# A change to a kernel

A Trainium2 kernel in raw Bass. Each change is traced through the code before it is run; then its result is given, and at the end why.

## The inputs

The reference program's inputs, by name, type and shape:

~~~text
x: float32 [6250, 256]
src: int32 [200000]
dst: int32 [200000]
edge_attr_3: float32 [200000, 3]
L0_gnn_W: float32 [256, 256]
L0_gnn_a_src: float32 [8, 32]
L0_gnn_a_dst: float32 [8, 32]
L0_gnn_edge_W: float32 [256, 3]
L0_gnn_edge_b: float32 [256]
L0_gnn_bias: float32 [256]
L0_ffn_Wr: float32 [256, 8]
L0_ffn_br: float32 [8]
L0_ffn_W1: float32 [8, 256, 512]
L0_ffn_b1: float32 [8, 512]
L0_ffn_W2: float32 [8, 512, 256]
L0_ffn_b2: float32 [8, 256]
L0_ffn_gamma: float32 [256]
L0_ffn_beta: float32 [256]
~~~

## The kernel

This version passes the check below. Parts that the changes do not touch are left out, as marked.

~~~python
from contextlib import ExitStack
import concourse.bass as bass
from concourse import mybir
F32, BF16, I32, U32 = mybir.dt.float32, mybir.dt.bfloat16, mybir.dt.int32, mybir.dt.uint32
ALU, ACT, AX = mybir.AluOpType, mybir.ActivationFunctionType, mybir.AxisListType
P = 128
N, E = 6250, 200000
D, H, HD = 256, 8, 32
EF = 3
FF, NX, TOPK = 512, 8, 2
LN_EPS = 1e-5
CAPACITY = float(-(-N * 5 // (4 * NX)))
BIG = 1e30
ALL_ONES = -1
TILES = -(-N // P)
NT = TILES + TILES % 2
LASTROWS = N - (TILES - 1) * P
NODE_RING = 4
X_PIECES = 4
W = 4
SLOTS = P * W
Q = 16 // W
PAIRS = W // 2
EPP = -(-E // P)
PADS = P * EPP - E
ROWS_MAX = N + E // W + -(-PADS // W)
BLOCKS = -(-ROWS_MAX // P) // Q * Q + (Q if (-(-ROWS_MAX // P)) % Q else 0)
STEPS = BLOCKS // Q
GROUPS = -(-BLOCKS // P)
UNIT = 256
HALVES = SLOTS // UNIT
SUBS = 3
SUB = EPP // SUBS
assert SUB * SUBS == EPP and SLOTS == HALVES * UNIT and W == 2 * PAIRS
ROW = D + H
TABROW = D + 2 * H
DUMMY = TILES * P
SCRATCH = DUMMY
REC = 2 + EF + 1
# ... lines 40 to 42 left out
PLANES = 1 + EF
NOWHERE = float(1 << 23)
KA = 3 * EF
KE = 3 * (KA + 1)
ITEMS = 2 * BLOCKS
ITILES = -(-ITEMS // P)
# ... lines 49 to 56 left out
def merge_moments(nc, dve, stats, halves, moments, made, rows=(0, NT), before=0):
# ... lines 58 to 69 left out
class Scope(ExitStack):
# ... lines 71 to 73 left out
    def sb(self, name, shape, dt=F32):
        return self.enter_context(self.nc.sbuf_tensor(name, shape, dt))
    def ps(self, name, shape, dt=F32):
        return self.enter_context(self.nc.psum_tensor(name, shape, dt))
    def sem(self, name):
        return self.enter_context(self.nc.semaphore(name))
def store_table(nc, scr, b0, n, flags, places, stored):
    block = bass.ds(b0, n) if not isinstance(b0, int) else slice(b0, b0 + n)
    nc.sync.dma_start(scr["block_flags"][block, :, :], flags[0:n, :].unsqueeze(1).broadcast_to([n, H, P])).then_inc(stored, 16)
    nc.sync.dma_start(scr["block_places"][block, :], places[0:n, :]).then_inc(stored, 16)
def store_attrs(nc, scr, b0, n, parts, stored):
    block = bass.ds(b0, n) if not isinstance(b0, int) else slice(b0, b0 + n)
    nc.sync.dma_start(scr["block_attr"].rearrange("c (b s) -> b c s", s=SLOTS)[block, :, :], parts[0:n, :, :]).then_inc(stored, 16)
class Chain:
    def __init__(self, engine, sem, first=0):
        self.engine, self.sem, self.first, self.n = engine, sem, first, 0
# ... lines 90 to 92 left out
    def wait(self):
        if self.n:
            self.engine.wait_ge(self.sem, self.first + self.n)
def by_unit(v):
    return v.rearrange("p (u s) -> p u s", u=HALVES)
def move_words(nc, x, j, held, to, moved):
# ... lines 99 to 101 left out
    x.wait()
    x.link(nc.vector.scalar_tensor_tensor(to, moved, ALL_ONES, held, ALU.bitwise_xor, ALU.bitwise_and))
    x.wait()
# ... lines 105 to 112 left out
def make_rows_of(nc, x, words, base, base_mod, t, ro, flags, item, last_ok, apart, row_id):
    x.wait()
# ... lines 115 to 117 left out
    near, ok, place, new = t["near"][:, :], t["ok"][:, :], t["place"][:, :], t["new"][:, :]
    x.link(nc.vector.scalar_tensor_tensor(apart, words.rearrange("p (r k) -> p k r", k=W), float(1 << VALID_AT),
                                          row_id.unsqueeze(1).broadcast_to([P, W, P]), ALU.is_lt, ALU.mult))
    x.wait()
# ... lines 122 to 124 left out
    x.wait()
    x.link(nc.vector.tensor_scalar(near, near, base_mod, None, ALU.subtract))
    x.wait()
    x.link(nc.vector.tensor_scalar(near, near, P - 1, None, ALU.bitwise_and))
    x.wait()
    x.link(nc.vector.scalar_tensor_tensor(place, near, 1.0, ok, ALU.add, ALU.mult))
    x.wait()
# ... lines 132 to 135 left out
    x.wait()
# ... lines 137 to 139 left out
def round_attrs(nc, x, i, attrs, parts):
    x.wait()
    x.link(nc.vector.tensor_copy(part_of(parts, i), attrs))
def leave_attrs(nc, x, i, attrs, parts):
    x.wait()
    x.link(nc.vector.tensor_tensor(attrs, attrs, part_of(parts, i), ALU.subtract))
def prologue(nc, a, scr, keep):
    with Scope(nc) as m:
        x_all = keep["x1"]
        ids_in = m.sb("ids_in", [P, 2, EPP + 1], I32)
# ... lines 150 to 156 stand in the diff
        prefix = m.sb("prefix", [P, 1])
        corner = m.sb("corner", [P, SUBS, P])
        unit_at = m.sb("unit_at", [P, GROUPS, HALVES])
# ... lines 160 to 162 left out
        sub_i = m.sb("sub_i", [P, GROUPS * HALVES], I32)
# ... lines 164 to 172 left out
        ro = keep["ro"]
# ... lines 174 to 184 left out
        xn = m.sb("xn", [P, 2, D])
        xnT = m.sb("xnT", [P, 2, 2, P])
        w_nat = m.sb("w_nat", [P, 2, D])
        w_ext = m.sb("w_ext", [P, 2, TABROW])
# ... lines 189 to 201 stand in the diff
        compared = work[:, 1, :].bitcast(BF16)[:, 0:GROUPS * HALVES * SUBS * P]
        way, keeps, far_way = work[:, 0, 0:SLOTS], work[:, 0, SLOTS:2 * SLOTS].bitcast(I32), work[:, 0, 2 * SLOTS:3 * SLOTS].bitcast(I32)
        turned, moved = (work[:, 1, i * SLOTS:(i + 1) * SLOTS].bitcast(I32) for i in range(2))
        small = {n: work[:, 1, 2 * SLOTS + i * P:2 * SLOTS + (i + 1) * P] for i, n in enumerate(("near", "ok", "place", "new"))}
        small["near"] = small["near"].bitcast(I32)
        planes = work[:, 2:4, :].rearrange("p i e -> p (i e)")[:, 0:PLANES * SLOTS].rearrange("p (f s) -> p f s", f=PLANES)
        parts = ids_in[:, :, :].rearrange("p i e -> p (i e)").bitcast(BF16)[:, 0:KA * SLOTS].rearrange("p (f s) -> p f s", f=KA)
        subs = attr[:, 0:GROUPS * HALVES * SUB].rearrange("p (c e) -> p c e", c=GROUPS * HALVES)
        words = rec[:, :, :].rearrange("p e w -> p (e w)")
        run = SLOTS * REC
        in_words = EPP * REC // run
        assert in_words + 1 == GROUPS and run <= EPP * EF
        runs = [(words[:, g * run:(g + 1) * run] if g < in_words else attr[:, 0:run]).rearrange("p (e w) -> p e w", w=REC) for g in range(GROUPS)]
        rec_i = rec[:, :, :].bitcast(I32)
        assert 3 * SLOTS <= EPP and PLANES * SLOTS <= 2 * EPP and 4 * P <= SLOTS and KA * SLOTS <= 4 * EPP and GROUPS * HALVES * SUBS * P <= 2 * EPP and GROUPS * HALVES * SUB <= EPP * EF
        names = """pads dst_loaded src_loaded attr_loaded w_loaded zeros_made consts_made ident_made table last_up
# ... lines 218 to 224 stand in the diff
        s_runs = [keep["pool_dma"][f"runs{i}"] for i in range(GROUPS)]
        s_stored = [m.sem(f"s_node_stored{i}") for i in range(NODE_RING)]
        s_x = [m.sem(f"s_x_loaded{i}") for i in range(X_PIECES)]
# ... lines 228 to 234 stand in the diff
                step(t, t, 0)
            turns = last_step // NODE_RING
            with engine.Fori(0, turns - 1) as i:
                for u in range(NODE_RING):
                    step(i * NODE_RING + NODE_RING + u, u, i + 1)
            for t in range(turns * NODE_RING, last_step):
                step(t, t % NODE_RING, t // NODE_RING)
# ... lines 242 to 244 left out
        def _(sp):
            most, whole, rest = (P - 1) // 16 * 16, P - 1, EPP - PADS
# ... lines 247 to 251 left out
            sp.dma_start(dst_i[0:1, 1:EPP + 1], ids[0:EPP].rearrange("(p e) -> p e", p=1)).then_inc(s["dst_loaded"], 16)
            sp.dma_start(dst_i[whole:P, 0:rest + 1], ids[whole * EPP - 1:E].rearrange("(p e) -> p e", p=1)).then_inc(s["dst_loaded"], 16)
            for p0, p1 in ((0, most), (most, whole)):
                sp.dma_start(src_i[p0:p1, :], a["src"][p0 * EPP:p1 * EPP].rearrange("(p e) -> p e", e=EPP)).then_inc(s["src_loaded"], 16)
            sp.dma_start(src_i[whole:P, 0:rest], a["src"][whole * EPP:E].rearrange("(p e) -> p e", p=1)).then_inc(s["src_loaded"], 16)
            for p0, p1 in ((0, most), (most, whole)):
                sp.dma_start(attr[p0:p1, :], flat[p0 * EPP * EF:p1 * EPP * EF].rearrange("(p e) -> p e", p=p1 - p0)).then_inc(s["attr_loaded"], 16)
            sp.dma_start(attr[whole:P, 0:rest * EF], flat[whole * EPP * EF:E * EF].rearrange("(p e) -> p e", p=1)).then_inc(s["attr_loaded"], 16)
# ... lines 260 to 264 left out
            sp.dma_start(keep["item_row"][:, 0:D], a["gnn_bias"].partition_broadcast(P)).then_inc(s["bias_loaded"], 16)
            sp.wait_ge(s["table"], SLOT_AT)
            sp.dma_start(scr["slots"].rearrange("(p s) e -> p (s e)", s=SUBS), slot).then_inc(s["slots_stored"], 16)
            sp.wait_ge(s["rec_pad_made"], 1)
            sp.dma_start(scr["records"][P * EPP:P * EPP + UNIT, :].rearrange("(p e) w -> p (e w)", p=P), rec_pad[:, :]).then_inc(s["rec_stored"], 16)
            sp.wait_ge(s["attr_copied"], 1)
            sp.wait_ge(s["rec_filled"], 3)
            sp.dma_start(scr["records"][0:P * EPP, :].rearrange("(p e) w -> p (e w)", p=P), words).then_inc(s["rec_stored"], 16)
            sp.wait_ge(s["dummy_made"], 4)
            sp.dma_start(scr["sums"][OUTSCR:SUM_ROWS, :].rearrange("(t p) n -> p t n", p=P),
                         zero[:, :].unsqueeze(1).broadcast_to([P, ITILES, ROW])).then_inc(s["dummy_stored"], 16)
            sp.dma_start(scr["rows"][DUMMY:DUMMY + P, :], dummy[:, :]).then_inc(s["dummy_stored"], 16)
            def store(t, b):
                sp.wait_ge(s["rows_made"], t + 1)
                to = block_of(scr["rows"].rearrange("(t p) n -> t p n", p=P), t)
                sp.dma_start(to[:, :], out_rows[:, b, :]).then_inc(s_stored[b], 16)
            node_loop(nc.sync, lambda: None, lambda t, b, turn: store(t, b), NT - 1)
            sp.wait_ge(s["rows_out"], 1)
# ... lines 283 to 291 left out
        def _(pool):
# ... lines 293 to 313 left out
            nc.gpsimd.iota(keep["even_i"][:, :], pattern=[[0, 1]], base=1, channel_multiplier=1).then_inc(s["merge_consts"], 1)
            nc.gpsimd.iota(keep["lane_i"][:, :], pattern=[[0, 1]], base=0, channel_multiplier=1).then_inc(s["merge_consts"], 1)
            nc.gpsimd.iota(keep["own"][:, :], pattern=[[P, ITILES]], base=OUTSCR, channel_multiplier=1,
                           allow_small_or_imprecise_dtypes=True).then_inc(s["merge_consts"], 1)
            nc.gpsimd.iota(keep["tile_at"][:, :], pattern=[[1, NT]], base=0, channel_multiplier=0,
                           allow_small_or_imprecise_dtypes=True).then_inc(s["merge_consts"], 1)
            nc.gpsimd.iota(keep["node_id"][:, :], pattern=[[Q * P, NT]], base=0, channel_multiplier=Q,
                           allow_small_or_imprecise_dtypes=True).then_inc(s["merge_consts"], 1)
            nc.gpsimd.iota(keep["after_p"][:, :], pattern=[[0, 1]], base=1, channel_multiplier=1,
                           allow_small_or_imprecise_dtypes=True).then_inc(s["merge_consts"], 1)
            nc.gpsimd.memset(keep["before"][:, :], 1.0).then_inc(s["merge_consts"], 1)
            nc.gpsimd.memset(keep["later"][:, :], 1.0).then_inc(s["merge_consts"], 1)
            pool.wait_ge(s["merge_consts"], 8)
            nc.gpsimd.affine_select(out=keep["before"][:, :], in_=keep["before"][:, :], compare_op=ALU.is_gt, fill=0.0, base=0,
                                    pattern=[[1, NT]], channel_multiplier=-1).then_inc(s["merge_consts"], 1)
            nc.gpsimd.affine_select(out=keep["later"][:, :], in_=keep["later"][:, :], compare_op=ALU.is_gt, fill=0.0, base=0,
                                    pattern=[[1, ITILES]], channel_multiplier=-1).then_inc(s["merge_consts"], 1)
# ... lines 331 to 334 left out
            pool.dma_start(enc_f[KA:KA + 1, :], a["edge_b"].rearrange("(o n) -> o n", o=1)).then_inc(s["enc_loaded"], 16)
# ... lines 336 to 338 left out
            for c in range(GROUPS * HALVES):
                pool.indirect_dma_start(subs[:, c, :], None, scr["slots"],
                                        bass.IndirectOffsetOnAxis(ap=sub_i[:, c:c + 1], axis=0)).then_inc(s_subs, 16)
# ... lines 342 to 347 left out
            for j in range(3):
                pool.dma_start(keep["expander"][KA * j:KA * (j + 1), :], enc_p[0:KA, j, :]).then_inc(s["enc_moved"], 16)
                pool.dma_start(keep["expander"][3 * KA + j:3 * KA + j + 1, :], enc_p[KA:KA + 1, j, :]).then_inc(s["enc_moved"], 16)
# ... lines 351 to 354 left out
            for g in range(GROUPS):
                pool.wait_ge(s_runs[g], 16 * HALVES)
                to = planes[:, 1:, :] if g == 0 else keep["planes"][:, g - 1, 1:, :]
# ... lines 358 to 363 stand in the diff
            pe.wait_ge(s["ident_made"], 2)
            for i in range(2):
                for o in range(2):
                    last = nc.tensor.transpose(p_w[:, (2 * i + o) * P:(2 * i + o + 1) * P],
                                               w_nat[:, o, i * P:(i + 1) * P], keep["ident"][:, :])
# ... lines 369 to 375 left out
            for n, (col, made) in enumerate(((t1, FIRST_LAST_AT), (t1, ROW_LAST_AT))):
                pe.wait_ge(s["table"], made)
                nc.tensor.transpose(p_last, col[:, EPP - 1:EPP], keep["ident"][:, :]).then_inc(s["last_up"], 1)
                pe.wait_ge(s["table"], made + 1)
                nc.tensor.transpose(p_carry, carry_row[0:1, n, 0:P], keep["ident"][0:1, 0:1]).then_inc(s["last_down"], 1)
# ... lines 381 to 384 left out
            def transpose_tile(t, b):
                pe.wait_ge(s["xn_made"], t + 1)
                if not early(t, 2):
                    pe.wait_ge(s["xT_moved"], t - 1)
                for i in range(2):
                    last = nc.tensor.transpose(p_xT[b][:, i, :], xn[:, b, i * P:(i + 1) * P], keep["ident"][:, :])
                last.then_inc(s["xT_made"], 1)
            def project_tile(t, b):
                pe.wait_ge(s["xT_moved"], t + 1)
                if not early(t, 2):
                    pe.wait_ge(s["rows_made"], t - 1)
                for i in range(2):
                    last = nc.tensor.matmul(p_h[b][:, :], xnT[:, b, i, :], w_ext[:, i, :], start=(i == 0), stop=(i == 1))
# ... lines 398 to 401 left out
                project_tile(0, 0)
            def step(t, b, turn):
                transpose_tile(t + 2, b % 2)
# ... lines 405 to 410 stand in the diff
            last.then_inc(s["base_up"], 1)
        @block.scalar
        def _(act):
# ... lines 414 to 419 left out
            nc.scalar.copy(rec[:, :, 2:2 + EF], attr[:, :].rearrange("p (e f) -> p e f", f=EF)).then_inc(s["attr_copied"], 1)
            act.wait_ge(s["dst_loaded"], 64)
            nc.scalar.copy(rec[:, :, 2 + EF], dst_i[:, 1:EPP + 1]).then_inc(s["rec_filled"], 1)
            act.wait_ge(s["table"], SLOT_AT)
            nc.scalar.copy(rec[:, :, 0], slot).then_inc(s["rec_filled"], 1)
# ... lines 425 to 439 left out
            def move_transposed(t, b):
# ... lines 441 to 443 left out
                nc.scalar.copy(xnT[:, b, :, :], p_xT[b][:, :, :]).then_inc(s["xT_moved"], 1)
            def make_rows(t, b, stored):
                act.wait_ge(s["h_made"], t + 1)
                if not early(t, NODE_RING):
                    act.wait_ge(s_stored[b], stored * 16)
                nc.scalar.copy(out_rows[:, b, :], p_h[b % 2][:, :]).then_inc(s["rows_made"], 1)
# ... lines 450 to 467 left out
        def _(dve):
# ... lines 469 to 520 left out
                nc.vector.tensor_scalar(corner[:, i, :], keep["ident"][:, :], slot[:, i * SUB:i * SUB + 1], None, ALU.mult).then_inc(s["corner_made"], 1)
# ... lines 522 to 568 left out
            def make_words(x, g, to):
                far = float(g * P * SLOTS)
                dve.wait_ge(s_runs[g], 16 * HALVES)
                x.wait()
                x.link(nc.vector.scalar_tensor_tensor(way, runs[g][:, :, 0], far, slot_at[:, :, :].rearrange("p u s -> p (u s)"),
                                                      ALU.subtract, ALU.subtract))
                x.wait()
                nc.vector.tensor_scalar(keeps, way, float(UNIT - 1), float(ALL_ONES), ALU.is_le, ALU.mult)
                x.link(nc.vector.tensor_scalar(far_way, way, float(UNIT - 1), float(UNIT), ALU.min, ALU.add))
                x.wait()
                x.link(nc.vector.scalar_tensor_tensor(to, far_way, WAY_AT, runs[g].bitcast(I32)[:, :, 1], ALU.logical_shift_left, ALU.bitwise_or))
                x.wait()
                x.link(nc.vector.tensor_tensor(to, to, keeps, ALU.bitwise_and))
# ... lines 582 to 599 left out
            dve.wait_ge(s["attrs_out"], 1)
            for j in reversed(range(WAY_BITS)):
                move_words(nc, x, j, held, to, moved[:, :])
                move_attrs(nc, x, j, planes[:, 1:, :], moved[:, :])
                held, to = to, held
                if j == WAY_BITS - 2:
                    find_bases()
            make_rows_of(nc, x, held, base[:, 0:1], base_mod[:, 0:1], small, ro, flags, keep["item"][:, 0, 1:2], keep["last_ok"][:, 0:1],
# ... lines 608 to 622 stand in the diff
            dve.wait_ge(s["base_moved"], 1)
FIRST_LAST_AT, ROW_LAST_AT, SLOT_AT = 3, 11, 15
RING = 2
# ... lines 626 to 644 left out
    return Step(k).of(k // RING, k % RING)
def edge_loop(nc, a, scr, keep):
    with Scope(nc) as m:
# ... lines 648 to 663 stand in the diff
        below = m.sb("below", [P, Q, W, H])
        weighted = m.sb("weighted", [P, Q, W, ROW])
        sums = m.sb("sums", [P, RING, Q, ROW])
# ... lines 667 to 672 left out
        item_i = m.sb("item_i", [P, GROUPS, 2], I32)
        last_new = m.sb("last_new", [P, GROUPS])
        lane = m.sb("lane", [P, 1])
        sum_row_at = m.sb("sum_row_at", [P, GROUPS])
# ... lines 677 to 687 stand in the diff
        p_pick = m.ps("p_pick", [P, 512])
        p_turn = m.ps("p_turn", [P, 512])
        p_sum = [m.ps(f"p_sum{i}", [P, 512]) for i in range(2)]
        p_near = p_pick[:, 0:TABROW]
        p_rowT, p_back = p_turn[0:Q * H, 0:P], p_turn[:, 2 * P:2 * P + Q * H]
        p_weight = p_turn[:, 3 * P:3 * P + Q * W * H].rearrange("p (q k h) -> p q k h", q=Q, k=W)
        assert Q * W * H <= P
# ... lines 695 to 720 left out
        p_chain = [one[:, :, :].rearrange("p j n -> p (j n)")[:, 0:ROW] for one in p_enc[2:4]]
        p_gain, p_past, p_at = p_pick[:, 0:GROUPS], p_pick[0:NT, P:2 * P + 1], p_pick[:, 3 * P:3 * P + NT]
        last_n = ITEMS - (ITILES - 1) * P
        item_rows = lambda t: P if t < ITILES - 1 else last_n
        blocks_in = lambda g: min(P, BLOCKS - g * P)
        s_attr = [m.sem(f"s_attr_loaded{i}") for i in range(RING)]
# ... lines 727 to 742 stand in the diff
        turn = P // Q
        rest = STEPS - RING - 2 - (GROUPS - 1) * turn
        assert rest > 2 and turn % RING == 0
        def base_of(engine, q, b):
            col = keep["base_i"][0:1, q.s * Q + b:q.s * Q + b + 1] if isinstance(q.s, int) else keep["base_i"][0:1, bass.ds(q.s * Q + b, 1)]
            return engine.value_load(col, min_val=0, max_val=SCRATCH)
        @block.sync
        def _(sp):
            def load_attr(q):
# ... lines 752 to 755 left out
                for j in range(3):
                    sp.dma_start(attrT[KA * j:KA * (j + 1), q.par, :, :].rearrange("c q e -> c (q e)"), v).then_inc(s_attr[q.par], 16)
            def load_flags(q):
                if q.since(RING):
                    sp.wait_ge(s["tops"], q.prev().s)
                rows = scr["block_flags"].rearrange("(n q) h r -> n (q h) r", q=Q)
                sp.dma_start(flags[:, q.par, 0:P], block_of(rows, q.s)).then_inc(s_flags[q.par], 16)
            def load_places(q):
                if q.since(RING):
                    sp.wait_ge(s["picked"], Q * q.prev().s)
                rows = scr["block_places"].rearrange("(n q) r -> n (q r)", q=Q)
                v = rows[q.s:q.s + 1, :] if isinstance(q.s, int) else rows[bass.ds(q.s, 1), :]
                sp.dma_start(hotT[:, q.par, :, :].rearrange("p q r -> p (q r)"), v.broadcast_to([P, Q * P])).then_inc(s_places[q.par], 16)
            def load_windows(q):
                for b in range(Q):
# ... lines 771 to 773 left out
                    sp.dma_start(win[:, q.par, b, :], scr["rows"][bass.ds(node, P), :]).then_inc(s_win[q.par], 16)
            def store(q):
                sp.wait_ge(s["sums"], Q * q.s + Q)
                rows = scr["sums"][0:BLOCKS * P, :].rearrange("(n p q) e -> n p (q e)", q=Q, p=P)
                sp.dma_start(rows[q.s, :, :], sums[:, q.par, :, :].rearrange("p q e -> p (q e)")).then_inc(s_stored[q.par], 16)
# ... lines 779 to 783 left out
            def body(q):
# ... lines 785 to 787 left out
            def store_group(i, n):
                b0 = i * P + P
                sp.wait_ge(s["rows_out"], i + 1)
# ... lines 791 to 797 left out
            def items_in():
# ... lines 799 to 801 left out
                sp.dma_start(keep["item_row"][:, 0:ITEMS], flat_items[0:ITEMS].partition_broadcast(P)).then_inc(keep["items_loaded"], 16)
# ... lines 803 to 805 left out
            def last():
                store(straight(STEPS - 3))
                sp.wait_ge(s["tops_kept"], STEPS)
# ... lines 809 to 813 left out
                rows = scr["sums"][0:BLOCKS * P, :].rearrange("(n p q) e -> n p (q e)", q=Q, p=P)
                for b0, b1 in ((0, Q - 1), (Q - 1, Q)):
                    sp.wait_ge(s["sums"], Q * q.s + b1)
                    sp.dma_start(rows[q.s, :, b0 * ROW:b1 * ROW], sums[:, q.par, b0:b1, :].rearrange("p q e -> p (q e)")).then_inc(s["last_stored"], 16)
                for one in s_stored:
                    sp.wait_ge(one, 16 * (STEPS // RING - (1 if one is s_stored[q.par] else 0)))
# ... lines 820 to 841 left out
            for k in range(RING + (GROUPS - 1) * turn, STEPS - 2):
                body(straight(k))
# ... lines 844 to 847 left out
            last()
        @block.gpsimd
        def _(pool):
# ... lines 851 to 857 stand in the diff
                    if q.since(RING):
                        pool.wait_ge(s["weighted"], Q * q.prev().prev().s + b + 1)
                        nc.gpsimd.sem_inc(s["waited_by_pool"], 1)
                    if b or q.since(1):
                        pool.wait_ge(s["near"], Q * q.s + b)
                        nc.gpsimd.sem_inc(s["waited_by_pool"], 1)
                    for k in range(W):
                        pool.indirect_dma_start(src[:, q.par, b, k, :], None, scr["rows"],
                                                bass.IndirectOffsetOnAxis(ap=row_src[:, group % 2, k, at_block:at_block + 1], axis=0)
                                                ).then_inc(s_src[q.par][b], 16)
            def last():
# ... lines 869 to 873 left out
                for one in s_stored:
                    pool.wait_ge(one, 16 * early_steps // RING)
                for t in range(ITILES - 1):
                    pool.indirect_dma_start(keep["parts"][:, t, :], None, scr["sums"][0:early_steps * Q * P, :],
                                            bass.IndirectOffsetOnAxis(ap=keep["item_of"][:, t:t + 1], axis=0)).then_inc(parts_in, 16)
                q = straight(STEPS - 1)
                for one in s_stored:
                    pool.wait_ge(one, 16 * (STEPS // RING - (1 if one is s_stored[q.par] else 0)))
                pool.wait_ge(s["last_stored"], 32)
                t = ITILES - 1
                pool.indirect_dma_start(item_parts[0:last_n, t, :], None, scr["sums"],
                                        bass.IndirectOffsetOnAxis(ap=keep["item_of"][0:last_n, t:t + 1], axis=0)).then_inc(last_part_in, 16)
# ... lines 886 to 888 left out
                for t in range(ITILES):
                    n = item_rows(t)
                    pool.wait_ge(s["whole"], t + 1)
                    pool.indirect_dma_start(scr["sums"], bass.IndirectOffsetOnAxis(ap=keep["to"][0:n, t:t + 1], axis=0),
# ... lines 893 to 899 stand in the diff
                n = q.s * Q + b
                some = b or q.since(1)
                if b == 0:
# ... lines 903 to 911 left out
                if some:
                    pe.wait_ge(s["near"], n)
# ... lines 914 to 917 left out
            def turn_rows(q):
                if q.since(1):
                    pe.wait_ge(s["below"], q.s)
                nc.tensor.transpose(p_rowT, row_top[:, :, :].rearrange("p q h -> p (q h)"), keep["ident"][:, :]).then_inc(s["rowT"], 1)
            def turn_back(q):
                pe.wait_ge(s["tops"], q.s + 1)
                nc.tensor.sem_inc(s["waited_by_pe"], 1)
                nc.tensor.transpose(p_back, tops[:, q.par, :], keep["ident"][0:Q * H, 0:Q * H]).then_inc(s["back"], 1)
            def add_up(q, b):
# ... lines 927 to 931 left out
                if b > 1 or q.since(1):
                    pe.wait_ge(s["sums"], n - 1)
                for k in range(W):
# ... lines 935 to 944 stand in the diff
                group, u = divmod(q.s - RING, turn)
                pe.wait_ge(s["row_top"], q.s + 1)
                if 0 <= group < GROUPS - 1 and 0 <= u - TURNED_AT <= W:
                    turn_table(group + 1, u - TURNED_AT)
# ... lines 949 to 964 left out
            def count_blocks():
                pe.wait_ge(s["merge"], MERGE_READY)
                pe.wait_ge(s["near"], Q * STEPS)
# ... lines 968 to 976 left out
            def merge_items():
                pe.wait_ge(s["scale"], 1)
                for t in range(ITILES):
                    n = item_rows(t)
                    nc.tensor.transpose(p_scales[0:n, t, :], scale[:, t * P:t * P + n], keep["ident"][0:H, 0:H]).then_inc(s["scaled_up"], 1)
# ... lines 982 to 986 left out
                for t in range(ITILES):
# ... lines 988 to 998 left out
                        nc.tensor.matmul(p_past[:, P:P + 1], keep["before"][:, :], past[:, P - 1:P], start=True, stop=True).then_inc(s["carry"], 1)
                    if t == 4:
                        pe.wait_ge(s["at_made"], 1)
                        nc.tensor.transpose(p_at, sum_row, keep["ident"][0:NT, 0:NT]).then_inc(s["at_up"], 1)
            def last():
                body(straight(STEPS - 2), 1)
                count_blocks()
                q = straight(STEPS - 1)
# ... lines 1007 to 1009 left out
                add_up(q.prev(), 3)
                turn_back(q)
# ... lines 1012 to 1019 stand in the diff
            steps(body, last)
        @block.scalar
        def _(act):
# ... lines 1023 to 1030 stand in the diff
                act.wait_ge(s["apart"], n + 1)
                if q.since(RING):
                    act.wait_ge(s["summed"], Q * q.prev().prev().s + b + 1)
                nc.scalar.activation(hot[:, q.par, b, :], apart[:, :], ACT.Relu, scale=-1.0, bias=1.0).then_inc(s["hot"], 1)
# ... lines 1035 to 1040 left out
            def move_near(q, b):
                n = q.s * Q + b
                act.wait_ge(s["picked"], n + 1)
                if q.since(RING):
                    before = q.prev()
                    act.wait_ge(s["full"], before.s)
                    act.wait_ge(s["prod"], PAIRS * (Q * (before.s - 1) + b + 1))
                nc.scalar.copy(near[:, q.par, b, :], p_near).then_inc(s["near"], 1)
            def weights(q):
# ... lines 1050 to 1054 left out
                nc.scalar.activation(weighted[:, :, :, D:ROW].rearrange("p q k h -> p (q k) h"), of, ACT.Exp).then_inc(s["own_weight"], 1)
# ... lines 1056 to 1059 left out
            def move_sums(q, b):
                n = q.s * Q + b
                act.wait_ge(s["summed"], n + 1)
                if q.since(RING):
                    act.wait_ge(s_stored[q.par], 16 * q.turn)
                nc.scalar.copy(sums[:, q.par, b, :], p_sum[b % 2][:, 0:ROW]).then_inc(s["sums"], 1)
            def body(q, ahead=2):
# ... lines 1067 to 1107 left out
        def _(dve):
# ... lines 1109 to 1121 left out
            def scores(q):
# ... lines 1123 to 1126 left out
                nc.vector.tensor_tensor(flat(raw[:, :, :, :]), flat(dots[:, q.par, :, :, :]), flat(src[:, q.par, :, :, D:ROW]), ALU.add).then_inc(s["raw"], 1)
# ... lines 1128 to 1131 left out
                one = lambda v: v[:, :, :, :].rearrange("p q k h -> p (q k h)")
                nc.vector.scalar_tensor_tensor(one(score), one(full), 0.2, one(full), ALU.mult, ALU.max).then_inc(s["score"], 1)
# ... lines 1134 to 1160 left out
            def body(q, ahead=True):
# ... lines 1162 to 1203 left out
                nc.vector.tensor_tensor(own_end[:, :], last_node, keep["ident"][0:ITILES - 1, 0:ITILES - 1], ALU.mult).then_inc(s["merge"], 1)
# ... lines 1205 to 1212 left out
            def merge_together():
                for t in range(ITILES):
                    rows = P if t < ITILES - 1 else ITEMS - t * P
# ... lines 1216 to 1253 left out
            def scale_part(t):
# ... lines 1255 to 1257 left out
                nc.vector.tensor_tensor(item_parts[0:n, t, D:ROW], item_parts[0:n, t, D:ROW], scales[0:n, t, :], ALU.mult).then_inc(s["made"], 1)
            def scale_parts():
# ... lines 1260 to 1273 left out
                nc.vector.tensor_tensor_scan(past, sum_row, keep["before"][:, 0:1].broadcast_to([NT, P]), 0.0, ALU.add, ALU.add).then_inc(s["past"], 1)
                dve.wait_ge(s["carry"], 1)
                nc.vector.tensor_scalar(sum_row, past, p_past[:, P:P + 1], None, ALU.add).then_inc(s["at_made"], 1)
                dve.wait_ge(s["at_up"], 1)
# ... lines 1278 to 1284 stand in the diff
                attrs, words = keep["planes"][:, i, 1:PLANES, :], keep["planes"][:, i, 0, :].bitcast(I32)
                group = lambda v: v[:, i + 1:i + 2]
                if k == 0:
# ... lines 1288 to 1294 left out
                elif k == 2 * WAY_BITS:
# ... lines 1296 to 1299 left out
                    x.wait()
                    nc.vector.memset(last_new[:, 0:1], 0.0).then_inc(s["rows_out"], 1)
                elif k <= 2 * WAY_BITS + 5:
                    part, left = divmod(k - 2 * WAY_BITS - 1, 2)
                    (leave_attrs if left else round_attrs)(nc, x, part, attrs, parts)
                    if part == 2:
                        x.wait()
# ... lines 1307 to 1310 left out
            def add_bias(t):
                nc.vector.tensor_tensor(keep["x1"][:, t, :], keep["x1"][:, t, :], keep["item_row"][:, 0:D], ALU.add).then_inc(s["biased"], 1)
            y = Chain(dve, s["item"])
            def begin_items():
# ... lines 1315 to 1317 left out
                y.wait()
                y.link(nc.vector.tensor_copy(lane[:, :], keep["lane_i"][:, :]))
                y.wait()
                y.link(nc.vector.scalar_tensor_tensor(sum_row_at[:, :], lane[:, 0:1].broadcast_to([P, GROUPS]), 1.0 - P, keep["row_at"][:, :],
                                                      ALU.mult, ALU.add))
                y.wait()
                nc.vector.tensor_copy(item_i[:, :, 0], sum_row_at[:, :]).then_inc(s["items_made"], 1)
            def make_items():
                y.wait()
                y.link(nc.vector.tensor_tensor(last_new[:, :], item[:, :, 1], item[:, :, 0], ALU.not_equal))
                y.link(nc.vector.tensor_tensor(item_to[:, :], item[:, :, 1], item[:, :, 0], ALU.subtract))
                y.wait()
                y.link(nc.vector.tensor_tensor(last_new[:, :], last_new[:, :], last_ok[:, :], ALU.mult))
                y.wait()
                y.link(nc.vector.tensor_tensor(item_to[:, :], item_to[:, :], last_new[:, :], ALU.mult))
                y.link(nc.vector.tensor_tensor(item[:, :, 1], item[:, :, 1], keep["block_f"][:, :], ALU.add))
                y.wait()
                y.link(nc.vector.scalar_tensor_tensor(item_to[:, :], item_to[:, :], float(Q), sum_row_at[:, :], ALU.mult, ALU.add))
                y.link(nc.vector.tensor_tensor(item[:, :, 1], item[:, :, 1], last_ok[:, :], ALU.mult))
                y.wait()
# ... lines 1338 to 1350 left out
                place_gains()
                scale_parts()
            nc.vector.memset(flags[:, :, :], 0.0).then_inc(s["zeros_set"], 1)
# ... lines 1354 to 1361 stand in the diff
                body(straight(k))
            for i in range(GROUPS - 1):
                for u in range(turn):
                    body(straight(RING + i * turn + u))
# ... lines 1366 to 1368 left out
            for k in range(RING + (GROUPS - 1) * turn, STEPS - 2):
# ... lines 1370 to 1388 left out
def epilogue(nc, a, scr, keep, out):
# ... lines 1390 to 1396 left out
    with Scope(nc) as m:
# ... lines 1398 to 1440 left out
        block = m.enter_context(nc.Block())
# ... lines 1442 to 1465 left out
        def _(pool):
# ... lines 1467 to 1472 left out
            for g, (t0, t1) in enumerate(firsts):
                for t in range(t0, min(t1, TILES)):
                    rows = P if t < TILES - 1 else LASTROWS
# ... lines 1476 to 1489 left out
        def _(pe):
            def turn(t, b):
                rows = P if t < TILES - 1 else LASTROWS
# ... lines 1493 to 1496 left out
                    last = nc.tensor.transpose(p_turned[b][:, i, :], moe[:, t, i * P:(i + 1) * P], keep["ident"][:, :])
# ... lines 1498 to 1506 left out
                last = nc.tensor.transpose(p_up[1][:, i:i + 1], mean_row[0:1, i * P:(i + 1) * P], keep["ident"][0:1, 0:1])
# ... lines 1508 to 1751 left out
def build(nc, a, out):
    def dram(name, shape, dt=F32):
        return nc.dram_tensor("t_" + name, shape, dt, kind="Internal").ap()
    scr = dict(rows=dram("node_rows", (NT * P, TABROW)), slots=dram("edge_slots", (P * SUBS, SUB)),
               records=dram("edge_records", (P * EPP + UNIT, REC)), block_flags=dram("block_flags", (GROUPS * P, H, P)), block_places=dram("block_places", (GROUPS * P, P)), block_attr=dram("block_attr", (KA, GROUPS * P * SLOTS), BF16),
               items=dram("items", (GROUPS * P, 2)), item_of=dram("item_of", (GROUPS * P, 2), I32), sums=dram("block_sums", (SUM_ROWS, ROW)))
    with Scope(nc) as m:
        pool_dma = {n: m.sem("s_pool_" + n) for n in ("enc_loaded", "enc_moved", "subs", *(f"runs{g}" for g in range(GROUPS)), "parts", "last_part")}
        acc_loaded = [m.sem(f"s_acc_loaded{g}") for g in range(5)]
# ... lines 1761 to 1763 left out
def edge_part(nc, a, scr, whole):
    with Scope(nc) as m:
        keep = dict(
            whole, node_at=m.sb("node_at", [P, P]), expander=m.sb("expander", [KE, D], BF16),
            base_i=m.sb("base_i", [1, BLOCKS], I32), tops=m.sb("block_tops", [Q * H, STEPS, 2]),
            base_mod=m.sb("base_mod", [P, GROUPS]), base_tile=m.sb("base_tile", [P, GROUPS]),
            item_row=m.sb("item_row", [P, ITILES * P]), item_col=m.sb("item_col", [P, ITILES]), item_next=m.sb("item_next", [P, ITILES]),
            item_of=m.sb("item_of_in", [P, ITILES], I32), items_loaded=m.sem("s_items_loaded"),
            even_i=m.sb("item_even_i", [P, 1], I32), lane_i=m.sb("lane_i", [P, 1], I32), own=m.sb("item_own", [P, ITILES]), tile_at=m.sb("tile_at", [P, NT]),
            node_id=m.sb("node_id", [P, NT]), before=m.sb("before", [NT, NT]), later=m.sb("later", [ITILES - 1, ITILES]),
# ... lines 1774 to 1781 stand in the diff
            at_[0] += n
            assert at_[0] <= (GROUPS - 1) * PLANES * SLOTS
            return flat[0:rows, at_[0] - n:at_[0]]
# ... lines 1785 to 1806 left out
~~~

## The check

Each version is built for the chip and then run in the instruction-level simulator with its race detector on. The run must end, and the outputs must be finite and agree with the reference within bounds. A version can fail by a data race, a semaphore race, a deadlock, NaN or inf, wrong values, a read of memory that it has not written, or a refusal by the build. The simulator fills memory that was never written with NaN and refuses most reads of bytes that still belong to an earlier tile.

## Change 1, to the kernel above

~~~diff
--- before.py
+++ after.py
@@ -150,7 +150,7 @@
         dst_i, src_i = ids_in[:, 0, :], ids_in[:, 1, 0:EPP]
         attr = m.sb("attr", [P, EPP * EF])
         work = m.sb("work", [P, 4, EPP])
-        rec = m.sb("rec", [P, EPP, REC])
+        rec = keep["area"][:, :].rearrange("p (e w) -> p e w", w=REC)
         rec_pad = m.sb("rec_pad", [P, UNIT * REC // P])
         carry_row = m.sb("carry_row", [1, 2, P + 1])
         carry = m.sb("carry", [P, 2])
@@ -189,13 +189,14 @@
         a_diag = m.sb("a_diag", [P, 2, 2, H])
         a_col = m.sb("a_col", [P, 2, 2])
         out_rows = m.sb("out_rows", [P, NODE_RING, TABROW])
-        enc_f = m.sb("enc_f", [KA + 1, D])
-        enc_left = m.sb("enc_left", [KA + 1, D])
-        enc_p = m.sb("enc_p", [KA + 1, 3, D], BF16)
+        enc_f, enc_left = (keep["row_src"][0:KA + 1, 1, i * 2:i * 2 + 2, :].rearrange("p k r -> p (k r)").bitcast(F32) for i in range(2))
+        enc_p = keep["item_row"][0:KA + 1, D:D + 3 * D // 2].bitcast(BF16).rearrange("p (j n) -> p j n", j=3)
         p_xT = [m.ps(f"p_xT{i}", [P, 2, P]) for i in range(2)]
         p_h = [m.ps(f"p_h{i}", [P, TABROW]) for i in range(2)]
         p_w = m.ps("p_w", [P, 512])
         p_small = m.ps("p_small", [P, 512])
+        p_row = [*(one[:, 0, :] for one in p_xT), *(one[:, 0:P] for one in p_h), p_small[:, 0:P]]
+        assert len(p_row) == W + 1
         p_v, p_last, p_carry = p_small[:, 0:4 * H], p_small[0:1, 64:64 + P], p_small[:, 256:257]
         p_corner = p_w[:, 0:SUBS * P].rearrange("p (s q) -> p s q", s=SUBS)
         npos, t1, t2, slot = (work[:, i, :] for i in range(4))
@@ -218,7 +219,7 @@
             last_down attr_copied rec_filled rec_stored slots_stored rec_pad_made corner_made cornered subs_at counted diag_made wT_made v_made wext_made stats_made moments_made
             std_made rstd_made shift_made xn_made xT_made xT_moved h_made rows_made enc_split run_at
             attrs_out based moved attr_made rows_out table_stored base_up base_moved
-            dummy_made dummy_stored bias_loaded merge_consts""".split()
+            dummy_made dummy_stored bias_loaded merge_consts rows_up rows_turned""".split()
         s = {n: m.sem("s_" + n) for n in names}
         s.update({n: keep["pool_dma"][n] for n in ("enc_loaded", "enc_moved")})
         s_subs = keep["pool_dma"]["subs"]
@@ -228,7 +229,7 @@
         keep["spent"] += [*(s[n] for n in names), *s_stored, *s_x]
         piece = (TILES - 1) // X_PIECES
         assert piece * X_PIECES == TILES - 1 and piece % 4 == 0
-        block = m.enter_context(nc.Block())
+        block = m.enter_context(nc.Block(no_gpsimd_drain=True))
         def node_loop(engine, first, step, last_step):
             first()
             for t in range(NODE_RING):
@@ -358,6 +359,15 @@
                 nc.gpsimd.tensor_copy(to, runs[g][:, :, 2:2 + EF].rearrange("p s f -> p f s")).then_inc(s["attrs_out"], 1)
             pool.wait_ge(s["enc_moved"], 96)
             pool.wait_ge(s["merge_consts"], 10)
+            for b in range(NODE_RING):
+                pool.wait_ge(s_stored[b], 16 * len(range(b, NT - 1, NODE_RING)))
+            pool.wait_ge(s["dummy_stored"], 32)
+            pool.wait_ge(s["attrs_out"], GROUPS)
+            pool.wait_ge(s["rows_turned"], W + 1)
+            for b in range(Q):
+                for k in range(W):
+                    pool.indirect_dma_start(keep["src"][:, 0, b, k, :], None, scr["rows"],
+                                            bass.IndirectOffsetOnAxis(ap=keep["row_src"][:, 0, k, b:b + 1], axis=0)).then_inc(keep["s_src"][0][b], 16)
         @block.tensor
         def _(pe):
             pe.wait_ge(s["w_loaded"], 80)
@@ -405,6 +415,11 @@
                 project_tile(t + 1, 1 - b % 2)
             node_loop(nc.tensor, first, step, NT - 2)
             project_tile(NT - 1, (NT - 1) % 2)
+            pe.wait_ge(s["rows_out"], 1)
+            pe.wait_ge(s["xT_moved"], NT)
+            pe.wait_ge(s["rows_made"], NT)
+            for k in range(W + 1):
+                nc.tensor.transpose(p_row[k], ro[:, k, :], keep["ident"][:, :]).then_inc(s["rows_up"], 1)
             pe.wait_ge(s["based"], 1)
             for g in range(GROUPS):
                 last = nc.tensor.transpose(p_w[0:1, g * P:(g + 1) * P], base[:, g:g + 1], keep["ident"][:, :])
@@ -608,15 +623,18 @@
                          moved[:, :].bitcast(F32).rearrange("p (k r) -> p k r", k=W), keep["node_at"][:, :])
             x.wait()
             nc.vector.memset(firsts[:, 0, 0:1], 0.0).then_inc(s["rows_out"], 1)
+            for g in range(1, GROUPS):
+                make_words(x, g, keep["planes"].bitcast(I32)[:, g - 1, 0, :])
             for i in range(3):
                 round_attrs(nc, x, i, planes[:, 1:, :], parts)
                 if i < 2:
                     leave_attrs(nc, x, i, planes[:, 1:, :], parts)
             x.wait()
             nc.vector.memset(firsts[:, 0, 1:2], 0.0).then_inc(s["attr_made"], 1)
-            for g in range(1, GROUPS):
-                make_words(x, g, keep["planes"].bitcast(I32)[:, g - 1, 0, :])
-            x.wait()
+            for k in range(W + 1):
+                dve.wait_ge(s["rows_up"], k + 1)
+                turned_to = keep["row_src"][:, 0, k, :] if k < W else keep["row_near"][:, 0, :]
+                nc.vector.tensor_copy(turned_to, p_row[k]).then_inc(s["rows_turned"], 1)
             dve.wait_ge(s["attrs_out"], GROUPS)
             dve.wait_ge(s["base_up"], 1)
             nc.vector.tensor_copy(keep["base_i"][:, :], p_w[0:1, 0:BLOCKS]).then_inc(s["base_moved"], 1)
@@ -648,16 +666,14 @@
         attrT = m.sb("attrT", [KE, RING, Q, SLOTS], BF16)
         flags = m.sb("flags_in", [Q * H, RING, P + 1])
         win = m.sb("win", [P, RING, Q, TABROW])
-        src = m.sb("src_in", [P, RING, Q, W, TABROW])
-        apart = m.sb("apart", [P, P])
+        src = keep["src"]
+        apart = keep["rest"][:, 0:P]
         hot = m.sb("hot", [P, RING, Q, P])
         hotT = m.sb("hotT", [P, RING, Q, P])
         near = m.sb("near", [P, RING, Q, TABROW])
         prod = m.sb("prod", [P, W, D])
         dots = m.sb("dots", [P, RING, Q, W, H])
-        raw = m.sb("raw", [P, Q, W, H])
-        full = m.sb("full", [P, Q, W, H])
-        score = m.sb("score", [P, Q, W, H])
+        raw, full, score = (keep["rest"][:, i * P:(i + 1) * P].rearrange("p (q k h) -> p q k h", q=Q, k=W) for i in (1, 2, 3))
         row_top = m.sb("row_top", [P, Q, H])
         run = m.sb("run", [Q * H, P])
         tops = m.sb("tops", [Q * H, 2, P])
@@ -677,11 +693,11 @@
         turned = m.sb("l_words_turned", [P, SLOTS], I32)
         moved = m.sb("l_moved", [P, SLOTS], I32)
         ro = keep["ro"]
-        row_src = m.sb("row_src", [P, 2, W, P], I32)
-        row_near = m.sb("row_near", [P, 2, P])
+        row_src, row_near = keep["row_src"], keep["row_near"]
         head_flags = m.sb("l_flags", [P, P])
         parts = m.sb("l_parts", [P, KA, SLOTS], BF16)
-        small = {n: m.sb("l_rows_" + n, [P, P], dt) for n, dt in (("near", I32), ("ok", F32), ("place", F32))}
+        small = {n: m.sb("l_rows_" + n, [P, P], dt) for n, dt in (("near", I32), ("ok", F32))}
+        small["place"] = keep["rest"][:, 4 * P:5 * P]
         small["new"] = head_flags
         last_of = m.sb("last_of", [ITILES - 1, 1])
         p_enc = [m.ps(f"p_enc{i}", [P, 2, D]) for i in range(4)]
@@ -727,16 +743,16 @@
         s_flags = [m.sem(f"s_flags_loaded{i}") for i in range(RING)]
         s_places = [m.sem(f"s_places_loaded{i}") for i in range(RING)]
         s_win = [m.sem(f"s_win_loaded{i}") for i in range(RING)]
-        s_src = [[m.sem(f"s_gathered{i}{q}") for q in range(Q)] for i in range(RING)]
+        s_src = keep["s_src"]
         s_stored = [m.sem(f"s_sums_stored{i}") for i in range(RING)]
         names = """waited_by_pe waited_by_pool ones_set zeros_set apart hot far hotT picked near enc prod dots raw full score row_top rowT run tops back below
             weight own_weight weighted merge summed sums tops_kept biased moved rows_out rows_up rows_turned attr_made table_stored item items_made items_stored
             tops_in gains_up gains hots past_up past carry at_made at_up sum_at twice chain_run chain_tops
             fall scale scaled_up scales made chained whole last_up over put last_stored""".split()
         s = {n: m.sem("l_" + n) for n in names}
-        block = m.enter_context(nc.Block())
-        def steps(body, last):
-            for k in range(STEPS - 2):
+        block = m.enter_context(nc.Block(no_gpsimd_drain=True))
+        def steps(body, last, begin=0):
+            for k in range(begin, STEPS - 2):
                 body(straight(k))
             last()
         assert STEPS % RING == 0 and Q == 4
@@ -851,7 +867,7 @@
             def gather(q):
                 group, first = divmod(q.s, turn)
                 if first == 0:
-                    pool.wait_ge(s["rows_turned"], (W + 1) * (group + 1))
+                    pool.wait_ge(s["rows_turned"], (W + 1) * group)
                     nc.gpsimd.sem_inc(s["waited_by_pool"], 1)
                 for b in range(Q):
                     at_block = first * Q + b
@@ -893,7 +909,7 @@
                                             whole[0:n, t, :], None).then_inc(s["put"], 16)
                 pool.wait_ge(s["put"], 16 * ITILES)
             nc.gpsimd.memset(attrT[:, :, :, :], 1.0).then_inc(s["ones_set"], 1)
-            steps(gather, last)
+            steps(gather, last, 1)
         @block.tensor
         def _(pe):
             def front(q, b):
@@ -935,10 +951,9 @@
                     last = nc.tensor.matmul(p_sum[b % 2][:, 0:ROW], hot[:, q.par, b, :], weighted[:, b, k, :], start=(k == 0), stop=(k == W - 1))
                 last.then_inc(s["summed"], 1)
             def turn_table(group, k):
-                if group:
-                    pe.wait_ge(s["rows_out"], group)
-                if group or k:
-                    pe.wait_ge(s["rows_turned"], (W + 1) * group + k)
+                pe.wait_ge(s["rows_out"], group)
+                if group > 1 or k:
+                    pe.wait_ge(s["rows_turned"], (W + 1) * (group - 1) + k)
                 nc.tensor.transpose(p_turn[:, P:2 * P], ro[:, k, :], keep["ident"][:, :]).then_inc(s["rows_up"], 1)
             def body(q, ahead=2):
                 n, before = q.next(), q.prev()
@@ -1012,8 +1027,6 @@
                 for b in range(Q):
                     add_up(q, b)
                 merge_items()
-            for k in range(W + 1):
-                turn_table(0, k)
             for b in range(Q):
                 front(straight(0), b)
             front(straight(1), 0)
@@ -1023,8 +1036,8 @@
             def make_hot(q, b):
                 n = q.s * Q + b
                 group, at_block = divmod(n, P)
-                if at_block == 0:
-                    act.wait_ge(s["rows_turned"], (W + 1) * (group + 1))
+                if at_block == 0 and group:
+                    act.wait_ge(s["rows_turned"], (W + 1) * group)
                 if b or q.since(1):
                     act.wait_ge(s["hot"], n)
                 nc.scalar.activation(apart[:, :], keep["node_at"][:, :], ACT.Abs, bias=row_near[:, group % 2, at_block:at_block + 1]).then_inc(s["apart"], 1)
@@ -1278,7 +1291,7 @@
                 nc.vector.tensor_tensor(keep["sum_at"][:, :], p_at, keep["node_id"][:, :], ALU.add).then_inc(s["sum_at"], 1)
                 dve.wait_ge(s["sum_at"], 1)
             def keep_turned(group, k):
-                dve.wait_ge(s["rows_up"], (W + 1) * group + k + 1)
+                dve.wait_ge(s["rows_up"], (W + 1) * (group - 1) + k + 1)
                 turned_to = row_src[:, group % 2, k, :] if k < W else row_near[:, group % 2, :]
                 nc.vector.tensor_copy(turned_to, p_turn[:, P:2 * P]).then_inc(s["rows_turned"], 1)
             def expand(i, k):
@@ -1354,8 +1367,6 @@
             nc.vector.memset(head_flags[:, 0:1], -BIG)
             dve.wait_ge(s["zeros_set"], 1)
             x = Chain(dve, s["moved"])
-            for k in range(W + 1):
-                keep_turned(0, k)
             for b in range(Q):
                 front(straight(0), b)
             for k in range(RING):
@@ -1774,8 +1785,13 @@
             to=m.sb("chain_to", [P, ITILES], I32), planes=m.sb("kept_planes", [P, GROUPS - 1, PLANES, SLOTS]),
             row_at=m.sb("row_at", [P, GROUPS]), base=m.sb("base", [P, GROUPS]), block_f=m.sb("block_f", [P, GROUPS]),
             item=m.sb("item", [P, GROUPS, 2]), after_p=m.sb("after_p", [P, 1]), last_ok=m.sb("last_ok", [P, GROUPS]),
-            ro=m.sb("ro", [P, W + 1, P]),
+            ro=m.sb("ro", [P, W + 1, P]), area=m.sb("area", [P, EPP * REC]),
+            row_src=m.sb("row_src", [P, 2, W, P], I32), row_near=m.sb("row_near", [P, 2, P]),
+            s_src=[[m.sem(f"s_gathered{i}{q}") for q in range(Q)] for i in range(RING)],
         )
+        gathered = RING * Q * W * TABROW
+        keep["src"] = keep["area"][:, 0:gathered].rearrange("p (i q k n) -> p i q k n", i=RING, q=Q, k=W)
+        keep["rest"] = keep["area"][:, gathered:]
         prologue(nc, a, scr, keep)
         flat, at_ = keep["planes"][:, :, :, :].rearrange("p g f s -> p (g f s)"), [0]
         def over_planes(rows, n):
~~~

### Trace

1. The hunks, in order.
- `rec` becomes a view of the new `keep["area"]`.
- `enc_f`, `enc_left` become F32 views of `row_src[0:10, 1]`; `enc_p` a BF16 view of `item_row`.
- `p_row`: five views over `p_xT[0..1]`, `p_h[0..1]`, `p_small[:, 0:P]`.
- Prologue semaphores `rows_up`, `rows_turned`; prologue block gets `no_gpsimd_drain=True`.
- Prologue Pool: four kinds of wait, then 16 gathers into `src[:, 0]` on `s_src[0][b]`.
- Prologue PE: three waits, five transposes of `ro` into `p_row`.
- Prologue DVE: `make_words` moved before the rounding, one `x.wait()` dropped, five copies out of `p_row`.
- Edge loop: `src`, `apart`, `raw`, `full`, `score`, `small["place"]` become views of `area`; `row_src`, `row_near`, `s_src` come from `keep`.
- Edge block gets `no_gpsimd_drain=True`; `steps` takes `begin`; Pool starts at step 1.
- Counts of `rows_turned` and `rows_up` drop by one group on Pool, PE, ACT, DVE; group 0's turns removed.
- `edge_part` allocates `area`, `row_src`, `row_near`, `s_src`.

2. Numbers. TILES = 49, NT = 50, Q = 4, EPP = 1563, PADS = 64, ROWS_MAX = 56266, BLOCKS = 440, STEPS = 110, GROUPS = 4, turn = 32, REC = 6, TABROW = 272, DUMMY = 6272. `area` has 9378 words. `gathered` = 2·4·4·272 = 8704, so `rest` has 674 words and its views end at 640. They fit. `raw` is 128 = 4·4·8 words, matching its rearrange.

3. The enc views. Half 1 of `row_src` is 4·128 words; each view takes 256 = D words. `enc_p` covers `item_row` columns 256..640, 768 BF16 = 3·256; the bias load writes columns 0..256, disjoint. The `expander` moves finish under `pool.wait_ge(s["enc_moved"], 96)` (6 DMAs). Half 1 of `row_src` and `item_row[:, 0:ITEMS]` are next written in the edge block. The split arithmetic is left out.

4. Gather against the node-row stores. `node_loop(nc.sync, ..., NT - 1)` stores t = 0..48: four first, `turns` = 12, the loop covers 4..47, the tail is 48. Slot 0 gets 13 stores, the others 12. Pool waits 16·len(range(b, 49, 4)) = 208, 192, 192, 192, which match. `dummy_stored` 32 covers the two DMAs, including rows 6272..6399. All rows of `scr["rows"]` are written before the gathers.

5. Gather writes over `rec`. `src[:, 0]` is words 0..4352. `runs[0]` is words 0..3072, `runs[1]` 3072..6144, `runs[2]` 6144..9216. Readers in the printed lines: the `records` store, Pool's attribute copies, DVE's `make_words`. The run loads overwrite `words` and must already follow the store; those lines are left out. Pool's copies are closed by `pool.wait_ge(s["attrs_out"], GROUPS)`.

6. DVE reads of `runs[1]` in `make_words`: are they complete before the gathers? The `way` read and the `to` read of `runs[g]` are each linked and followed by `x.wait()` in the same function. All of that precedes the five copies, and Pool waits `rows_turned` 5. The move of `make_words` puts these reads ahead of that increment. The final `bitwise_and` of g = 3 is awaited by the `x.wait()` that opens `round_attrs`, which replaces the dropped wait. `way`, `keeps`, `far_way` lie in `work[:, 0]`, while rounding uses `work[:, 2:4]` and `ids_in`: no overlap.

7. PE transposes into `p_row`. `rows_out` 1 follows `x.wait()` after `make_rows_of`, so `ro` is written. ACT's reads of `p_xT` and `p_h` increment `xT_moved` and `rows_made` once per tile. PE transposes tiles up to step 47 + 2 = 49 and projects tile 49, so 50 is the expected total; ACT's loop is left out. `p_small` held `p_v`, `p_last`, `p_carry`. The `w_ext` that depends on `p_v` precedes every projection, and the carries precede `slot`, hence `ro`. Their readers are left out.

8. PSUM banks. The Trainium skill, "PSUM — Partial Sum Buffer", warns that two engines on one bank and quadrant collide even at different columns. DVE reads `p_row[k]` after `rows_up` k+1 while PE writes `p_row[k+1]`, a different tensor. `p_xT[i]` is 1024 bytes, `p_h[i]` 1088, `p_small` 2048. Whether two `p_xT` share a bank rests on the allocator, which is left out; the node loop already has PE writing `p_xT[b]` with only `xT_moved` t−1 awaited, so ACT's read of the other is concurrent there, which needs separate banks. `p_w` is another tensor again. DVE copies F32 from PSUM to I32 SBUF, the form of `keep_turned`, with node numbers below 2^24.

9. Prologue ordering for deadlock. PE: `rows_out`, transposes, then `based`. `find_bases()` runs before `rows_out`. DVE waits `rows_up`, then `base_up`. Pool waits on DVE; DVE waits on Pool only for `attrs_out` 4, raised before the new Pool waits. No cycle.

10. Edge counts. Group 1: PE k = 0 waits `rows_out` 1 only; k = 1..4 wait `rows_turned` k; DVE waits `rows_up` k+1. Group 2, k = 0 waits 5. Group 3 ends at 15. Pool at q.s = 32 waits 5, at 64 waits 10, at 96 waits 15; ACT at block 128 waits 5. Totals agree: 3·5 = 15. The first write of `p_turn[:, P:2P]` has no earlier reader now. Bank exclusion against `p_rowT` and `p_back` depends on placement at `TURNED_AT`, unchanged.

11. Gathers across the block edge. `s_src[0][b]` reaches 64 from the prologue DMAs, the amount step 0 gave before; the semaphores are not added to `spent`. Consumers' waits are left out, and their counts are unchanged in total. Step 1 now waits `near` 4 + b with no preceding step 0 on Pool; step 2 rewrites slot 0 after `weighted` b+1. `waited_by_pool` loses increments; no printed line waits on it. In-flight gathers write words 0..4352; `rest` starts at 8704. They read `row_src[:, 0, k, 0:4]`, rewritten only for group 2, long after their data were consumed. The gathers read `scr["rows"]`, which the edge loop also only reads.

12. Removed drains. Other prologue Pool work is awaited: `enc_moved`, `merge_consts` 10, `attrs_out` 4, `s_runs`. The edge Pool ends on `put` 16·ITILES, and its memset signals `ones_set`. Slot 1 of `src` and `rest` overlay `runs[1]`, `runs[2]` and, from word 9216, the tail of `rec`, whose readers finished in the prologue. What the flag does at block exit the Trainium skill does not say.

13. Space. Edge loop: `area` 37512 bytes replaces `src` 34816 plus five 512-byte tiles, growth 136 bytes. Prologue: `row_src` and `row_near` add 5120, the enc tiles free 3584. The total cannot be formed.

14. Weighing. No printed line shows a fault. The riskiest new access is the prologue gather into `src[:, 0]` over `runs[0]` and `runs[1]`, closed by `pool.wait_ge(s["rows_turned"], W + 1)` and the `attrs_out` wait. Residual risk lies in DMAs crossing the block edge and in left-out waits. The forecast is a pass.

Verdict before the run: it passes the check (chance of passing: 62 in 100).

### Result

The version passed the check.

## Why change 1 passed

A near version failed with a data race:

~~~text
PsumBankConflict: PSUM bank conflict (core 0): DVE READ(p_xT0) and the earlier PE WRITE(p_xT0) both use PSUM bank 0, partitions 0-31, and nothing orders them: the earlier instruction is PE instruction #215 and engine DVE is only synchronized with PE instructions through #214.
Prior Instruction I-438 :  PE Matmult out=[dt.float32@p_xT0_set+128:[[256, 128], [1, 128]]] in=[dt.float32@ident_set:[[128, 128], [1, 128]], dt.float32@ro_set+128:[[640, 128], [1, 128]]] start_tensor_calc=True stop_tensor_calc=True is_transpose=True tile_size=(128, 128) tile_position=(0, 0)  update:S[s_rows_up]++1
[cut]
~~~

From that version to this one:

~~~diff
--- before.py
+++ after.py
@@ -195,7 +195,7 @@
         p_h = [m.ps(f"p_h{i}", [P, TABROW]) for i in range(2)]
         p_w = m.ps("p_w", [P, 512])
-        p_row = [p_xT[0][:, 0, :], p_xT[0][:, 1, :], p_xT[1][:, 0, :], p_xT[1][:, 1, :], p_h[0][:, 0:P]]
+        p_small = m.ps("p_small", [P, 512])
+        p_row = [*(one[:, 0, :] for one in p_xT), *(one[:, 0:P] for one in p_h), p_small[:, 0:P]]
         assert len(p_row) == W + 1
-        p_small = m.ps("p_small", [P, 512])
         p_v, p_last, p_carry = p_small[:, 0:4 * H], p_small[0:1, 64:64 + P], p_small[:, 256:257]
         p_corner = p_w[:, 0:SUBS * P].rearrange("p (s q) -> p s q", s=SUBS)
~~~

The easiest place to break was the new prologue hand-off of five transposes from PE to DVE. PE issues them with no wait between them, and DVE waits only `dve.wait_ge(s["rows_up"], k + 1)` before copying `p_row[k]`, so PE may write `p_row[k+1]` during that read. The Trainium skill, "PSUM — Partial Sum Buffer", states the rule: two engines on one bank and quadrant collide even at disjoint columns, and on trn2 the colliding read mostly returns wrong data.

The line that keeps it right is `p_row = [*(one[:, 0, :] for one in p_xT), *(one[:, 0:P] for one in p_h), p_small[:, 0:P]]`: five different tensors, one per transpose. The allocator is not printed; the pass shows the simulator found no unordered shared bank among them.

The near version used `p_xT[0][:, 0, :]` and `p_xT[0][:, 1, :]`, 512 bytes each, inside one 1024-byte tensor. Its message names I-438, reading `ro_set+128` and writing `p_xT0_set+128`, which is k = 1, in bank 0. The DVE read of `p_xT0` is synchronized only through #214, so it is the copy for k = 0: the copy for k = 1 waits for `rows_up` 2, which I-438 itself raises. The node loop also writes both halves of `p_xT[b]`, but there `last.then_inc(s["xT_made"], 1)` fires after both, and `xT_moved` holds back the next write. This version on a chip: not run.

The trace in hindsight. Step 8 decided it: DVE reads `p_row[k]` while PE writes a different tensor. One clause is too wide: step 9 says DVE waits on Pool only for `attrs_out` 4, but the printed code also has `dve.wait_ge(s["attrs_out"], 1)` and, in `make_words`, `dve.wait_ge(s_runs[g], 16 * HALVES)` on semaphores of `pool_dma`. Pool itself passes `s_runs` and raises `attrs_out` before its new waits, so the conclusion of no cycle holds. Step 8 inferred separate banks from the node loop, the allocator being unprinted. Steps 3, 5, 7 and 11 rested on left-out lines, step 12 on the unknown effect of `no_gpsimd_drain`, and step 13 formed no total. The pass settles the space, and, in the simulator only, the totals of 50 for `xT_moved` and `rows_made`, the gathers crossing the block edge and the bank placement.

To carry over. When PE writes a run of PSUM outputs without waiting and another engine reads each after its own increment, check that each output lies in a bank that no later write of the run touches; two halves of one small PSUM tensor share a bank.
